# A change to a kernel

A Trainium2 kernel in Tile for eight cores. Each change is traced through the code before it is run; then its result is given, and at the end why.

## The inputs

From the reference program:

~~~python
kernel_name = 'mk_seq_postln_d1_jaxref_r8_49c361'
_drawn_inputs = setup_float32
def setup_float32(seed: int=0):
    np.random.seed(seed)
    _w = jnp.asarray
    def _L0_attn_setup():
        import jax, jax.numpy as jnp
        import numpy as np
        N_HEAD = 16
        N_EMBED = 256
        N_BLOCK = 256
        THETA = 10000.0
        def _rope_cos_sin(n_head, head_dim):
            freqs = THETA ** (-(jnp.arange(0, head_dim, 2, dtype=jnp.float32) / head_dim))
            t = jnp.arange(n_head, dtype=jnp.float32)
            ang = jnp.outer(t, freqs)
            return (jnp.cos(ang)[None, :, None, :], jnp.sin(ang)[None, :, None, :])
        def _apply_rope(x, cos, sin):
            B, H, T, hd = x.shape
            xp = x.reshape(B, H, T, hd // 2, 2)
            a, b = (xp[..., 0], xp[..., 1])
            out = jnp.stack([a * cos - b * sin, a * sin + b * cos], axis=-1)
            return out.reshape(B, H, T, hd)
        key = jax.random.key(0)
        ks = jax.random.split(key, 5)
        E = N_EMBED
        x = jax.random.normal(ks[0], (2, 256, E), dtype=jnp.float32)
        s = 1.0 / np.sqrt(E)
        w_attn = jax.random.normal(ks[1], (E, 3 * E), dtype=jnp.float32) * s
        b_attn = jnp.zeros((3 * E,), dtype=jnp.float32)
        w_proj = jax.random.normal(ks[2], (E, E), dtype=jnp.float32) * s
        b_proj = jnp.zeros((E,), dtype=jnp.float32)
        return {'x': x, 'w_attn': w_attn, 'b_attn': b_attn, 'w_proj': w_proj, 'b_proj': b_proj}
    _L0_attn_in = _L0_attn_setup()
    def _L0_ffn_setup():
        import jax, jax.numpy as jnp
        import numpy as np
        D_MODEL = 256
        FFN = 512
        N_EXPERTS = 8
        TOP_K = 2
        key = jax.random.key(0)
        k1, k2, k3, k4 = jax.random.split(key, 4)
        scale = 0.02
        hidden_states = jax.random.normal(k1, (4, 128, D_MODEL), dtype=jnp.float32)
        router_w = jax.random.normal(k2, (N_EXPERTS, D_MODEL), dtype=jnp.float32) * scale
        ws = jax.random.normal(k3, (N_EXPERTS, 2 * FFN, D_MODEL), dtype=jnp.float32) * scale
        w2s = jax.random.normal(k4, (N_EXPERTS, D_MODEL, FFN), dtype=jnp.float32) * scale
        return {'hidden_states': hidden_states, 'router_w': router_w, 'ws': ws, 'w2s': w2s}
    _L0_ffn_in = _L0_ffn_setup()
    _d = {'L0_attn_x': _L0_attn_in['x'], 'L0_attn_w_attn': _L0_attn_in['w_attn'], 'L0_attn_b_attn': _L0_attn_in['b_attn'], 'L0_attn_w_proj': _L0_attn_in['w_proj'], 'L0_attn_b_proj': _L0_attn_in['b_proj'], 'L0_ffn_router_w': _L0_ffn_in['router_w'], 'L0_ffn_ws': _L0_ffn_in['ws'], 'L0_ffn_w2s': _L0_ffn_in['w2s']}
    _x0 = _d['L0_attn_x']
    _d['L0_attn_x'] = jax.random.normal(jax.random.fold_in(jax.random.key(0), 1), (4, 512, 256), dtype=_x0.dtype)
    del _x0
    return _d
def setup_float32(seed=0):
    import zlib
    import numpy as np
    out = dict(_drawn_inputs(seed))
    spreads = {'L0_attn_b_attn': (0.0, 0.751), 'L0_attn_b_proj': (0.0, 0.1)}
    factors = {'L0_ffn_router_w': 3.812, 'L0_ffn_ws': 3.319, 'L0_ffn_w2s': 3.322}
    for name, (base, spread) in spreads.items():
        noise = np.random.default_rng([zlib.crc32(name.encode()), seed]).standard_normal(out[name].shape)
        drawn = base * np.exp(spread * noise) if base else spread * noise
        out[name] = jnp.asarray(drawn.astype(out[name].dtype))
    for name, factor in factors.items():
        out[name] = (out[name] * factor).astype(out[name].dtype)
    return out
def setup_inputs():
    return {k: jnp.asarray(v).astype(jnp.bfloat16) for k, v in setup_float32(0).items()}
~~~

## The kernel

This version passes the check below.

~~~python
from contextlib import ExitStack
import concourse.bass as bass
from concourse import mybir
BF = mybir.dt.bfloat16
FH = mybir.dt.float16
F32 = mybir.dt.float32
U32 = mybir.dt.uint32
I32 = mybir.dt.int32
ALU = mybir.AluOpType
AX = mybir.AxisListType
ACTF = mybir.ActivationFunctionType
NEG = -1.0e30
EPS = 1e-5
LIM2 = 75.0 * 75.0
H, HD, E, D, T, CAP = 16, 16, 8, 256, 512, 64
def input_shard_spec():
    return {"L0_attn_x": (("core_a", "core_b"), None, None)}
def layernorm(nc, work, dst, src, mhalf):
    stats = work.tile([128, 6], F32, name="stats", tag="stats")
    mv = work.tile([128, 2], F32, name="mv", tag="mv")
    rs = work.tile([128, 1], F32, name="rs", tag="rs")
    nc.vector.bn_stats(stats[:], src)
    nc.vector.bn_aggr(mv[:], stats[:])
    nc.vector.tensor_scalar(rs[:], mv[:, 1:2], EPS, None, op0=ALU.add)
    nc.gpsimd.tensor_tensor(rs[:], rs[:], mhalf[:], op=ALU.pow)
    nc.vector.tensor_scalar(dst, src, mv[:, 0:1], rs[:], op0=ALU.subtract, op1=ALU.mult)
    return rs
class Banks:
    def __init__(self, pool, banks):
        self.pool, self.banks, self.n = pool, banks, 0
    def tile(self, shape, dtype, name, tag=None):
        bank = self.banks[self.n % len(self.banks)]
        self.n += 1
        return self.pool.tile(shape, dtype, name=f"{name}_b{bank}_{self.n}", offset=2048 * bank)
def safe_path(nc, ins, pools, g, res):
    const, work, psS, psM, psO = pools
    x, w_attn, b_attn = ins["L0_attn_x"], ins["L0_attn_w_attn"], ins["L0_attn_b_attn"]
    id_b, ones, brow, wp, rw_sb = g["id_b"], g["ones"], g["brow"], g["wp"], g["rw_sb"]
    wsT, w2T, mhalf, wa = g["wsT"], g["w2T"], g["mhalf"], g["wa"]
    x_sb = const.tile([128, 4, D], BF, name="x_sb")
    h_sp = g["h_sp"]
    for pos, blk in enumerate((h_sp, 1 - h_sp, 3 - h_sp, 2 + h_sp)):
        nc.sync.dma_start(out=x_sb[:, pos, :], in_=x[0, bass.ds(blk * 128, 128), :])
    id_f = const.tile([128, 128], F32, name="id_f")
    nc.gpsimd.tensor_copy(id_f[:], id_b[:])
    rwT = const.tile([128, 2, E], F32, name="rwT_s")
    p = psM.tile([128, 2, E], BF, name="pm", tag="pm")
    for k in range(2):
        nc.tensor.transpose(p[:, k, :], rw_sb[:, k * 128:(k + 1) * 128], id_b[0:E, 0:E])
    nc.vector.tensor_copy(rwT[:], p[:])
    wq_aug = const.tile([128, H, 32], BF, name="wq_aug")
    wk_aug = const.tile([128, H, 32], BF, name="wk_aug")
    nc.vector.memset(wq_aug[:], 0.0)
    nc.vector.memset(wk_aug[:], 0.0)
    ba = b_attn[:].rearrange("(o t h d) -> o t h d", o=1, t=3, h=H)
    nc.sync.dma_start(out=wq_aug[0:1, :, 0:HD], in_=ba[:, 0])
    nc.sync.dma_start(out=wk_aug[0:1, :, 0:HD], in_=ba[:, 1])
    dmask = const.tile([128, 128], BF, name="dmask_s")
    nc.gpsimd.memset(dmask[:], 0.0)
    nc.gpsimd.affine_select(out=dmask[:], in_=dmask[:], pattern=[[-1, 128]], base=0,
                            channel_multiplier=1, compare_op=ALU.is_ge, fill=NEG)
    iota8 = const.tile([128, E], F32, name="iota8")
    nc.gpsimd.iota(iota8[:], pattern=[[1, E]], base=0, channel_multiplier=0,
                   allow_small_or_imprecise_dtypes=True)
    nc.vector.memset(wk_aug[0:1, :, 16:17], 1.0)
    nc.vector.memset(wk_aug[32:33, :, 17:18], 1.0)
    nc.vector.memset(wk_aug[64:65, :, 18:19], 1.0)
    nc.vector.memset(wq_aug[32:33, :, 17:18], 1.0)
    nc.vector.memset(wq_aug[64:65, :, 18:19], 1.0)
    aug_k = const.tile([128, T], BF, name="aug_k")
    aug_q = const.tile([128, 2, 128], BF, name="aug_q")
    nc.vector.memset(aug_k[:], 0.0)
    nc.vector.memset(aug_q[:], 0.0)
    nc.vector.memset(aug_k[0:1, :], 1.0)
    nc.vector.memset(aug_q[0:1, :, :], 1.0)
    nc.vector.memset(aug_q[32:33, 0, :], 1.0)
    nc.vector.memset(aug_q[64:65, 1, :], 1.0)
    flag = const.tile([128, 2, 128], BF, name="flag")
    nc.vector.memset(flag[:], 0.0)
    nc.vector.memset(flag[32:33, 0, :], NEG)
    nc.vector.memset(flag[64:65, 1, :], NEG)
    h_v = g["h_v"]
    flag2 = flag[:].rearrange("p a b -> p (a b)")
    nc.vector.tensor_copy(aug_k[32:33, 128:256], flag2[32:33, bass.ds(h_v * 128, 128)])
    nc.vector.tensor_copy(aug_k[64:65, 384:512], flag2[64:65, bass.ds(h_v * 128, 128)])
    wq = const.tile([128, 2, H, 32], BF, name="wq")
    wk = const.tile([128, 2, H, 32], BF, name="wk")
    nc.vector.memset(wq[:], 0.0)
    nc.vector.memset(wk[:], 0.0)
    for k in range(2):
        nc.vector.tensor_copy(wq[:, k, :, 0:HD], wa[:, k, 0:D].rearrange("p (h d) -> p h d", h=H))
        nc.vector.tensor_copy(wk[:, k, :, 0:HD], wa[:, k, D:2 * D].rearrange("p (h d) -> p h d", h=H))
    xT = const.tile([128, 2, T], BF, name="xT_s")
    for pos in range(4):
        p = psM.tile([128, 2, 128], BF, name="pm", tag="pm")
        for k in range(2):
            nc.tensor.transpose(p[:, k, :], x_sb[:, pos, k * 128:(k + 1) * 128], id_b[:])
        nc.vector.tensor_copy(xT[:, :, pos * 128:(pos + 1) * 128], p[:])
    kT = const.tile([128, 4, T], BF, name="kT_s")
    qT = const.tile([128, 4, 2, 128], BF, name="qT_s")
    xq = xT[:].rearrange("p k (s two t) -> p k s two t", s=2, two=2)
    for c in range(4):
        p = psM.tile([128, T], F32, name="pm", tag="pm")
        for k in range(2):
            nc.tensor.matmul(p[:], wk[:, k, 4 * c:4 * c + 4, :], xT[:, k, :], start=k == 0, stop=False)
        nc.tensor.matmul(p[:], wk_aug[:, 4 * c:4 * c + 4, :], aug_k[:], start=False, stop=True)
        nc.vector.tensor_copy(kT[:, c, :], p[:])
        p = psM.tile([128, 2, 128], F32, name="pm", tag="pm")
        for k in range(2):
            nc.tensor.matmul(p[:], wq[:, k, 4 * c:4 * c + 4, :], xq[:, k, :, 0, :], start=k == 0, stop=False)
        nc.tensor.matmul(p[:], wq_aug[:, 4 * c:4 * c + 4, :], aug_q[:], start=False, stop=True)
        nc.vector.tensor_copy(qT[:, c], p[:])
    v = const.tile([128, 4, H, 17], BF, name="v_s")
    nc.vector.memset(v[:], 16.0)
    for pos in range(4):
        p = psM.tile([128, H, HD], F32, name="pm", tag="pm")
        for k in range(2):
            nc.tensor.matmul(p[:], xT[:, k, pos * 128:(pos + 1) * 128], wa[:, k, 2 * D:3 * D],
                             start=k == 0, stop=False)
        nc.tensor.matmul(p[:], ones[:], brow[:, 2 * D:3 * D], start=False, stop=True)
        nc.vector.tensor_copy(v[:, pos, :, 0:HD], p[:])
    def attention(s):
        n = 2 * (s + 1)
        diag = 2 * s
        negm = work.tile([128, H, 32], BF, name="negm", tag="negm")
        nc.vector.memset(negm[:], 0.0)
        qa = work.tile([128, 4, 128], BF, name="qa", tag="qa")
        o = psO.tile([128, H, 17], F32, name="po", tag="po")
        for c in range(4):
            for half in range(2):
                p = psS.tile([128, 2, 512], F32, name="ps", tag="ps")
                for jj in range(2):
                    r = slice(32 * (2 * half + jj), 32 * (2 * half + jj) + 32)
                    nc.tensor.matmul(p[:, jj, 0:n * 128], qT[r, c, s, :], kT[r, c, 0:n * 128],
                                     start=True, stop=True)
                for jj in range(2):
                    nc.tensor.matmul(p[:, jj, diag * 128:(diag + 1) * 128], id_b[:], dmask[:],
                                     start=False, stop=True, skip_group_check=True)
                hh = 4 * c + 2 * half
                nc.vector.tensor_reduce(negm[:, hh:hh + 2, 16:17], p[:, :, 0:n * 128], axis=AX.X,
                                        op=ALU.max, negate=True)
            p = psM.tile([128, 128], BF, name="pm", tag="pm")
            nc.tensor.transpose(p[:], negm[:, 4 * c:4 * c + 4, :], id_b[:])
            nc.vector.tensor_tensor(qa[:, c, :], p[:], qT[:, c, s, :], op=ALU.add)
        for c in range(4):
            for half in range(2):
                p = psS.tile([128, 2, 512], F32, name="ps", tag="ps")
                for b in range(n):
                    for jj in range(2):
                        r = slice(32 * (2 * half + jj), 32 * (2 * half + jj) + 32)
                        nc.tensor.matmul(p[:, jj, b * 128:(b + 1) * 128], kT[r, c, b * 128:(b + 1) * 128],
                                         qa[r, c, :], start=True, stop=True)
                hh = 4 * c + 2 * half
                pT = work.tile([128, 2, 4, 128], BF, name="pT_s", tag="pT_s")
                nc.scalar.activation(pT[:, :, 0:n, :].rearrange("p h b q -> p h (b q)"), p[:, :, 0:n * 128], ACTF.Exp)
                nc.gpsimd.affine_select(out=pT[:, :, diag, :], in_=pT[:, :, diag, :],
                                        pattern=[[0, 2], [1, 128]], base=0, channel_multiplier=-1,
                                        compare_op=ALU.is_ge, fill=0.0)
                for jj in range(2):
                    for b in range(n):
                        nc.tensor.matmul(o[:, hh + jj, :], pT[:, jj, b, :], v[:, b, hh + jj, :],
                                         start=b == 0, stop=b == n - 1)
        rec = work.tile([128, H, 1], F32, name="rec_s", tag="rec_s")
        nc.vector.reciprocal(rec[:], o[:, :, 16:17])
        on = work.tile([128, H, HD], BF, name="on_s", tag="on_s")
        nc.vector.tensor_tensor(on[:], o[:, :, 0:HD], rec[:].to_broadcast([128, H, HD]), op=ALU.mult)
        oT = work.tile([128, 2, 128], BF, name="oT_s", tag="oT_s")
        p = psM.tile([128, 2, 128], BF, name="pm", tag="pm")
        for k in range(2):
            nc.tensor.transpose(p[:, k, :], on[:, 8 * k:8 * k + 8, :], id_b[:])
        nc.vector.tensor_copy(oT[:], p[:])
        y = psM.tile([128, D], F32, name="pm", tag="pm")
        nc.tensor.matmul(y[:], id_b[:], x_sb[:, 2 * s, :], start=True, stop=False)
        nc.tensor.matmul(y[:], ones[:], brow[:, 3 * D:4 * D], start=False, stop=False)
        for k in range(2):
            nc.tensor.matmul(y[:], oT[:, k, :], wp[:, k, :], start=False, stop=k == 1)
        return y
    x2 = const.tile([128, 2, D], F32, name="x2_s")
    x2T = const.tile([128, 2, 2, 128], BF, name="x2T_s")
    comb = const.tile([128, 2, E], F32, name="comb_s")
    acc = const.tile([128, 2, D], F32, name="acc_s")
    def post(s, y):
        layernorm(nc, work, x2[:, s, :], y[:], mhalf)
        p = psM.tile([128, 2, 128], F32, name="pm", tag="pm")
        for k in range(2):
            nc.tensor.transpose(p[:, k, :], x2[:, s, k * 128:(k + 1) * 128], id_f[:])
        x2f = work.tile([128, 2, 128], F32, name="x2f_s", tag="x2f_s")
        nc.vector.tensor_copy(x2T[:, :, s, :], p[:])
        nc.vector.tensor_copy(x2f[:], p[:])
        lg = psM.tile([128, E], F32, name="pm", tag="pm")
        for k in range(2):
            nc.tensor.matmul(lg[:], x2f[:, k, :], rwT[:, k, :], start=k == 0, stop=k == 1)
        ls = work.tile([128, E], F32, name="ls_s", tag="ls_s")
        nc.vector.tensor_copy(ls[:], lg[:])
        top = work.tile([128, 8], F32, name="top_s", tag="top_s")
        idx = work.tile([128, 8], U32, name="idx_s", tag="idx_s")
        idf = work.tile([128, 2], F32, name="idf_s", tag="idf_s")
        nc.vector.max_with_indices(top[:], idx[:], ls[:])
        nc.vector.tensor_copy(idf[:], idx[:, 0:2])
        dl = work.tile([128, 1], F32, name="dl_s", tag="dl_s")
        w = work.tile([128, 2], F32, name="w_s", tag="w_s")
        nc.vector.tensor_tensor(dl[:], top[:, 0:1], top[:, 1:2], op=ALU.subtract)
        nc.scalar.activation(dl[:], dl[:], ACTF.Tanh, scale=0.5)
        nc.vector.tensor_scalar(w[:, 0:1], dl[:], 0.5, 0.5, op0=ALU.mult, op1=ALU.add)
        nc.vector.tensor_scalar(w[:, 1:2], dl[:], -0.5, 0.5, op0=ALU.mult, op1=ALU.add)
        c2 = work.tile([128, E], F32, name="c2_s", tag="c2_s")
        nc.vector.tensor_scalar(comb[:, s, :], iota8[:], idf[:, 0:1], w[:, 0:1], op0=ALU.is_equal, op1=ALU.mult)
        nc.vector.tensor_scalar(c2[:], iota8[:], idf[:, 1:2], w[:, 1:2], op0=ALU.is_equal, op1=ALU.mult)
        nc.vector.tensor_tensor(comb[:, s, :], comb[:, s, :], c2[:], op=ALU.add)
    def moe(e, s):
        p = psS.tile([128, 2, 4, 128], F32, name="ps", tag="ps")
        for gu in range(2):
            for i in range(4):
                for k in range(2):
                    nc.tensor.matmul(p[:, gu, i, :], wsT(e, k, 4 * gu + i),
                                     x2T[:, k, s, :], start=k == 0, stop=k == 1)
        sg = work.tile([128, 4, 128], BF, name="sg_s", tag="sg_s")
        nc.scalar.activation(sg[:], p[:, 0], ACTF.Silu)
        hT = work.tile([128, 4, 128], BF, name="hT_s", tag="hT_s")
        nc.vector.tensor_tensor(hT[:], p[:, 1], sg[:], op=ALU.mult)
        y = psO.tile([128, D], F32, name="po", tag="po")
        for i in range(4):
            nc.tensor.matmul(y[:], hT[:, i, :], w2T(e, i), start=i == 0, stop=i == 3)
        prev = x2[:, s, :] if e == 0 else acc[:, s, :]
        nc.vector.scalar_tensor_tensor(acc[:, s, :], y[:], comb[:, s, e:e + 1], prev, op0=ALU.mult, op1=ALU.add)
    for s in range(2):
        post(s, attention(s))
    for s in range(2):
        for e in range(E):
            moe(e, s)
    for s in range(2):
        layernorm(nc, work, res[:, s, :], acc[:, s, :], mhalf)
def kernel(tc, ins, outs):
    nc = tc.nc
    x = ins["L0_attn_x"]
    w_attn, b_attn = ins["L0_attn_w_attn"], ins["L0_attn_b_attn"]
    w_proj, b_proj = ins["L0_attn_w_proj"], ins["L0_attn_b_proj"]
    rw, ws, w2s = ins["L0_ffn_router_w"], ins["L0_ffn_ws"], ins["L0_ffn_w2s"]
    out = outs[0]
    with ExitStack() as st:
        const = st.enter_context(tc.sbuf_pool(name="const", bufs=1))
        work = st.enter_context(tc.sbuf_pool(name="work", bufs=2))
        big = st.enter_context(tc.sbuf_pool(name="big", bufs=4))
        psum = st.enter_context(tc.psum_pool(name="psum", bufs=1))
        st.enter_context(tc.manual_schedule())
        def bank(b, shape, dtype, name):
            return psum.tile(shape, dtype, name=name, offset=2048 * b)
        x_nat = const.tile([128, 4, D], BF, name="x_nat")
        nc.sync.dma_start(out=x_nat[:], in_=x[0].rearrange("(n p) d -> p n d", p=128))
        wa = const.tile([128, 2, 3 * D], BF, name="wa")
        wav = w_attn[:, :].rearrange("(k p) f -> p k f", p=128)
        nc.scalar.dma_start(out=wa[:, :, 0:2 * D], in_=wav[:, :, 0:2 * D])
        brow = const.tile([128, 4 * D], BF, name="brow")
        rw_sb = const.tile([E, D], BF, name="rw_sb")
        nc.sync.dma_start(out=rw_sb[:], in_=rw[:, :])
        wp = const.tile([128, 2, D], BF, name="wp")
        nc.sync.dma_start(out=wp[:], in_=w_proj[:, :].rearrange("(k p) f -> p k f", p=128))
        nc.gpsimd.memset(brow[:], 0.0)
        nc.scalar.dma_start(out=wa[:, :, 2 * D:3 * D], in_=wav[:, :, 2 * D:3 * D])
        nc.sync.dma_start(out=brow[0:1, 0:3 * D], in_=b_attn[:].rearrange("(o f) -> o f", o=1))
        nc.sync.dma_start(out=brow[0:1, 3 * D:4 * D], in_=b_proj[:].rearrange("(o f) -> o f", o=1))
        bv = const.tile([128, 1, D], BF, name="bv")
        bp = const.tile([128, 1, D], BF, name="bp")
        nc.scalar.dma_start(out=bv[:, 0], in_=b_attn[2 * D:3 * D].partition_broadcast(128))
        nc.scalar.dma_start(out=bp[:, 0], in_=b_proj[:].partition_broadcast(128))
        wsT_t = [const.tile([128, 2, 2048], BF, name=f"wsT{q}") for q in range(4)]
        w2T_t = [const.tile([128, 4, 512], BF, name=f"w2T{q}") for q in range(4)]
        for q in range(4):
            nc.sync.dma_start_transpose(out=wsT_t[q][:], in_=ws[2 * q:2 * q + 2].rearrange("e f d -> (e f) d"))
            nc.sync.dma_start_transpose(out=w2T_t[q][:], in_=w2s[2 * q:2 * q + 2].rearrange("e d f -> (e d) f"))
        def wsT(e, k, i):
            return wsT_t[e // 2][:, k, (e % 2) * 1024 + i * 128:(e % 2) * 1024 + (i + 1) * 128]
        def w2T(e, i):
            return w2T_t[e // 2][:, i, (e % 2) * D:(e % 2 + 1) * D]
        warm = const.tile([128, 512], BF, name="warm")
        nc.vector.memset(warm[:], 0.0)
        id_b = const.tile([128, 128], BF, name="id_b")
        nc.vector.memset(id_b[:], 1.0)
        ind = const.tile([128, 8, 16], BF, name="ind")
        nc.vector.memset(ind[:], 1.0)
        ind2 = ind[:].rearrange("p a b -> p (a b)")
        mhalf = const.tile([128, 1], F32, name="mhalf")
        nc.vector.memset(mhalf[:], -0.5)
        h_v = nc.vector.snap(nc.vector.partition_id() % 2)
        ones = const.tile([128, 128], BF, name="ones")
        nc.vector.memset(ones[:], 1.0)
        tri = const.tile([128, 128], BF, name="tri")
        nc.vector.memset(tri[:], 1.0)
        v = const.tile([128, 5, H, 17], FH, name="v")
        nc.vector.memset(v[:, 0:4, :, 16:17], 16.0)
        nc.vector.memset(v[:, 4], 0.0)
        lim = const.tile([1, 11], F32, name="lim")
        nc.vector.memset(lim[:, 0:8], float(CAP) + 0.5)
        nc.vector.memset(lim[:, 8:10], -127.5)
        nc.vector.memset(lim[:, 10:11], 256.5)
        tiny = const.tile([128, 1], F32, name="tiny")
        nc.scalar.activation(tiny[:], mhalf[:], ACTF.Exp)
        nc.gpsimd.affine_select(out=id_b[:], in_=id_b[:], pattern=[[-1, 128]], base=0,
                                channel_multiplier=1, compare_op=ALU.is_equal, fill=0.0)
        par_i = const.tile([128, 1], I32, name="par_i")
        nc.gpsimd.iota(par_i[:], pattern=[[0, 1]], base=0, channel_multiplier=1)
        nc.gpsimd.affine_select(out=ind[:], in_=ind[:], pattern=[[-16, 8], [0, 16]], base=0,
                                channel_multiplier=1, compare_op=ALU.is_ge, fill=0.0)
        nc.gpsimd.affine_select(out=ind[:], in_=ind[:], pattern=[[16, 8], [0, 16]], base=15,
                                channel_multiplier=-1, compare_op=ALU.is_ge, fill=0.0)
        id_h = const.tile([128, 128], FH, name="id_h")
        nc.gpsimd.tensor_copy(id_h[:], id_b[:])
        nc.gpsimd.affine_select(out=tri[:], in_=tri[:], pattern=[[1, 128]], base=-1,
                                channel_multiplier=-1, compare_op=ALU.is_ge, fill=0.0)
        iom = const.tile([128, CAP], BF, name="iom")
        nc.gpsimd.iota(iom[:], pattern=[[1, CAP]], base=-128, channel_multiplier=0,
                       allow_small_or_imprecise_dtypes=True)
        wpx = const.tile([128, 2, D + E], FH, name="wpx")
        nc.gpsimd.tensor_copy(wpx[:, :, 0:D], wp[:])
        h_p = nc.tensor.snap(nc.tensor.partition_id() % 2)
        d0 = bank(0, [128, 512], F32, "d0")
        for i in range(7):
            nc.tensor.matmul(d0[:], warm[:, 0:128], warm[:], start=True, stop=True)
        meo = const.tile([128, 2], F32, name="meo")
        nc.vector.tensor_scalar(par_i[:], par_i[:], 16, None, op0=ALU.bitwise_and)
        nc.vector.tensor_scalar(meo[:, 0:1], par_i[:], 8, None, op0=ALU.is_lt)
        nc.vector.tensor_scalar(meo[:, 1:2], par_i[:], 8, None, op0=ALU.is_gt)
        xT = const.tile([128, 2, T], BF, name="xT")
        px = [bank(6 + i, [128, 2, 2, 128], BF, f"px{i}") for i in range(2)]
        for n in range(4):
            for k in range(2):
                nc.tensor.transpose(px[n // 2][:, n % 2, k, :], x_nat[:, n, k * 128:(k + 1) * 128], id_b[:])
        for pos, blk in enumerate((h_v, 1 - h_v, 1 - h_v, h_v)):
            src = px[pos // 2][:, bass.ds(blk, 1)].rearrange("p o k t -> p (o k) t")
            nc.vector.tensor_copy(xT[:, :, pos * 128:(pos + 1) * 128], src)
        rst = const.tile([E, 6], F32, name="rst")
        rmv = const.tile([E, 2], F32, name="rmv")
        rwc = const.tile([E, 2, D], FH, name="rwc")
        rwf = const.tile([E, D], F32, name="rwf")
        bl = const.tile([E, 1], F32, name="bl")
        blf = const.tile([E, E], F32, name="blf")
        bld = const.tile([E, 2, E], FH, name="bld")
        def r0():
            nc.vector.bn_stats(rst[:], rw_sb[:])
            nc.vector.bn_aggr(rmv[:], rst[:])
            prod = const.tile([E, D], F32, name="prod")
            nc.vector.scalar_tensor_tensor(prod[:], rw_sb[:], rmv[:, 0:1], bp[0:E, 0, :], op0=ALU.subtract,
                                           op1=ALU.mult, accum_out=bl[:])
            nc.gpsimd.tensor_scalar(rwf[:], rw_sb[:], rmv[:, 0:1], None, op0=ALU.subtract)
            nc.gpsimd.tensor_copy(rwc[:, 0, :], rwf[:])
            nc.gpsimd.tensor_tensor(rwc[:, 1, :], rwf[:], rwc[:, 0, :], op=ALU.subtract)
            nc.gpsimd.tensor_scalar(blf[:], id_b[0:E, 0:E], bl[:], None, op0=ALU.mult)
            nc.gpsimd.tensor_copy(bld[:, 0, :], blf[:])
            nc.gpsimd.tensor_tensor(bld[:, 1, :], blf[:], bld[:, 0, :], op=ALU.subtract)
        mx = [const.tile([128, 10], BF, name=f"mx{s}") for s in range(2)]
        qz = const.tile([128, 2, 2, 2, 128], FH, name="qz")
        kT = const.tile([128, 2, T], FH, name="kT")
        sqk = const.tile([128, 2, T], BF, name="sqk")
        km2 = const.tile([128, 2], F32, name="km2")
        qm2 = const.tile([128, 2, 2], F32, name="qm2")
        pq = [bank(0, [128, 2, 128], F32, "pq0"), bank(4, [128, 2, 128], F32, "pq1")]
        pqn = [bank(1, [128, 2, 128], F32, "pqn0"), bank(5, [128, 2, 128], F32, "pqn1")]
        pk = [bank(6, [128, T], F32, "pk0"), bank(7, [128, T], F32, "pk1")]
        pkn = [bank(2, [128, T], F32, "pkn0"), bank(3, [128, T], F32, "pkn1")]
        sqq = [const.tile([128, 2, 128], BF, name=f"sqq{s}") for s in range(2)]
        sc = const.tile([128, 1], F32, name="sc")
        ok = const.tile([128, 2], F32, name="ok")
        def q_proj(s):
            for c in range(2):
                for k in range(2):
                    nc.tensor.matmul(pq[s][:, c, :], wa[:, k, 128 * c:128 * (c + 1)],
                                     xT[:, k, 256 * s:256 * s + 128], start=k == 0, stop=False)
                nc.tensor.matmul(pq[s][:, c, :], brow[:, 128 * c:128 * (c + 1)], ones[:], start=False, stop=True)
        def k_proj(c):
            for k in range(2):
                nc.tensor.matmul(pk[c][:], wa[:, k, D + 128 * c:D + 128 * (c + 1)], xT[:, k, :],
                                 start=k == 0, stop=k == 1)
        def v_proj(pv, half):
            for i in range(2):
                pos = 2 * half + i
                for k in range(2):
                    nc.tensor.matmul(pv[:, i], xT[:, k, pos * 128:(pos + 1) * 128], wa[:, k, 2 * D:3 * D],
                                     start=k == 0, stop=k == 1)
        def v_out(pv, half):
            nc.vector.tensor_tensor(v[:, 2 * half:2 * half + 2, :, 0:HD], pv[:],
                                    bv[:].rearrange("p o (h d) -> p o h d", h=H).to_broadcast([128, 2, H, HD]),
                                    op=ALU.add)
        rounds = []
        begun = [False, False]
        def qk(r_no):
            t, kap, qap, dests, diag, s = rounds[r_no]
            p = bank(2 * (r_no % 2), [128, 2, 2, 2, 128], F32, f"ps{r_no}")
            for c in range(2):
                for jj in range(2):
                    r = slice(32 * (2 * t + jj), 32 * (2 * t + jj) + 32)
                    nc.tensor.matmul(p[:, jj, c], kap(r, c), qap(r, c), start=True, stop=True)
            return p
        def ex(r_no, p):
            pT = big.tile([128, 2, 2, 2, 128], BF, name="pT", tag="pT")
            nc.scalar.activation(pT[:], p[:], ACTF.Exp, scale=sc[:] if rounds[r_no][5] else 1.0)
            if rounds[r_no][4]:
                pf = pT[:].rearrange("p a b e q -> p (a b e) q")
                nc.gpsimd.affine_select(out=pf, in_=pf, pattern=[[0, 8], [1, 128]], base=0,
                                        channel_multiplier=-1, compare_op=ALU.is_ge, fill=0.0)
            return pT
        def pv_acc(r_no, pT):
            t, kap, qap, dests, diag, _ = rounds[r_no]
            for c in range(2):
                for jj in range(2):
                    for e in range(2):
                        hh = 8 * c + 4 * t + 2 * jj + e
                        for s, vap in dests:
                            nc.tensor.matmul(o[s][:, hh, :], pT[:, jj, c, e, :], vap(hh),
                                             start=not begun[s], stop=True, skip_group_check=True)
                            begun[s] = True
        def q_of(s):
            return lambda r, c: qz[r, s, c]
        def k_of(pos):
            return lambda r, c: kT[r, c, pos * 128:(pos + 1) * 128]
        kvar = const.tile([128, 2, 128], FH, name="kvar")
        qvar = const.tile([128, 1, 512], FH, name="qvar")
        qvar4 = qvar[:].rearrange("p o (c e t) -> p (o c) e t", c=2, e=2)
        def v_var(s):
            blk = (4 - 3 * h_p, 3 + h_p)[s]
            return lambda hh: v[:, bass.ds(blk, 1), hh, :].rearrange("p o d -> p (o d)")
        def v_of(pos):
            return lambda hh: v[:, pos, hh, :]
        var = [(t, lambda r, c: kvar[r, c], lambda r, c: qvar4[r, c], [(0, v_var(0)), (1, v_var(1))], False, False) for t in range(2)]
        dgB = [(t, k_of(2), q_of(1), [(1, v_of(2))], True, False) for t in range(2)]
        for t in range(2):
            rounds.append((t, k_of(0), q_of(0), [(0, v_of(0))], True, True))
        rounds += var + dgB
        for t in range(2):
            for pos in (0, 1):
                rounds.append((t, k_of(pos), q_of(1), [(1, v_of(pos))], False, False))
        o = [None, None]
        def fill(n):
            for _ in range(n):
                nc.tensor.matmul(o[1][:], warm[:, 0:128], warm[:, 0:H * 17], start=not begun[1], stop=True,
                                 skip_group_check=True)
                begun[1] = True
        def q_sq(s):
            nc.scalar.activation(sqq[s][:], pq[s][:], ACTF.Square)
        q_proj(0)
        q_sq(0)
        q_proj(1)
        q_sq(1)
        k_proj(0)
        nc.scalar.activation(sqk[:, 0, :], pk[0][:], ACTF.Square)
        k_proj(1)
        nc.scalar.activation(sqk[:, 1, :], pk[1][:], ACTF.Square)
        r0()
        for s in range(2):
            nc.tensor.matmul(pqn[s][:], ind2, sqq[s][:], start=True, stop=True)
            nc.vector.tensor_reduce(qm2[:, s], pqn[s][:], axis=AX.X, op=ALU.max)
        for c in range(2):
            nc.tensor.matmul(pkn[c][:], ind2, sqk[:, c, :], start=True, stop=True)
            nc.vector.tensor_reduce(km2[:, c:c + 1], pkn[c][:], axis=AX.X, op=ALU.max)
        for e in range(2):
            nc.scalar.activation(qz[:, 0, :, e, :], pq[0][:], ACTF.Copy, scale=meo[:, e:e + 1])
        for ts in (slice(0, 128), slice(128, T)):
            for c in range(2):
                nc.scalar.copy(kT[:, c, ts], pk[c][:, ts])
        rwcT = const.tile([128, 2, 2, E], FH, name="rwcT")
        wpT = const.tile([128, 2, D], BF, name="wpT")
        p = bank(5, [128, 2, D], BF, "pwp")
        for k in range(2):
            for j in range(2):
                nc.tensor.transpose(p[:, j, k * 128:(k + 1) * 128], wp[:, k, j * 128:(j + 1) * 128], id_b[:])
        nc.scalar.copy(wpT[:], p[:])
        ps = {0: qk(0)}
        p = bank(6, [128, 2, 2, E], FH, "prw")
        for g in range(2):
            for k in range(2):
                nc.tensor.transpose(p[:, g, k, :], rwc[:, g, k * 128:(k + 1) * 128], id_h[0:E, 0:E])
        for c in range(2):
            nc.vector.tensor_scalar(mx[0][:, 8 + c:9 + c], km2[:, c:c + 1], qm2[:, 0, c:c + 1], LIM2,
                                    op0=ALU.mult, op1=ALU.is_le)
        cnt = bank(2, [128, 1], F32, "cnt")
        for c in range(2):
            nc.tensor.matmul(cnt[:], ones[:], mx[0][:, 8 + c:9 + c], start=c == 0, stop=c == 1)
        for c in range(2):
            nc.vector.tensor_scalar(ok[:, c:c + 1], km2[:, c:c + 1], qm2[:, 1, c:c + 1], LIM2,
                                    op0=ALU.mult, op1=ALU.is_le)
        nc.vector.tensor_scalar(sc[:], cnt[:], 255.5, None, op0=ALU.is_gt)
        nc.gpsimd.tensor_copy(mx[1][:, 8:10], ok[:])
        for c in range(2):
            nc.vector.scalar_tensor_tensor(qz[:, 1, c], pq[1][:, c, :].unsqueeze(1).to_broadcast([128, 2, 128]),
                                           ok[:, c:c + 1], meo[:].unsqueeze(2).to_broadcast([128, 2, 128]),
                                           op0=ALU.mult, op1=ALU.mult)
        ps[1] = qk(1)
        nc.vector.tensor_copy(qvar[:], qz[:].rearrange("p s c e t -> p s (c e t)")[:, bass.ds(1 - h_v, 1), :])
        nc.vector.tensor_copy(kvar[:], kT[:, :, bass.ds((3 - 2 * h_v) * 128, 128)])
        o[1] = bank(7, [128, H, 17], F32, "o1")
        fill(2)
        pv0 = bank(5, [128, 2, H, HD], F32, "pv0")
        v_proj(pv0, 0)
        pv1 = bank(4, [128, 2, H, HD], F32, "pv1")
        v_proj(pv1, 1)
        nc.vector.tensor_copy(rwcT[:], p[:])
        o[0] = bank(6, [128, H, 17], F32, "o0")
        v_out(pv0, 0)
        v_out(pv1, 1)
        xb = const.tile([128, 2, D], FH, name="xb")
        def x_own():
            for s, blk in enumerate((h_v, 3 - h_v)):
                nc.vector.tensor_tensor(xb[:, s:s + 1, :], x_nat[:, bass.ds(blk, 1), :], bp[:], op=ALU.add)
        x2h = [const.tile([128, D], FH, name=f"x2h{s}") for s in range(2)]
        frow = const.tile([1, 2, 11], F32, name="frow")
        xg = [const.tile([128, 2, E, CAP], FH, name=f"xg{s}") for s in range(2)]
        wT = [const.tile([128, 4, 128], FH, name=f"wT{s}") for s in range(2)]
        sel = [const.tile([128, E, CAP], BF, name=f"sel{s}") for s in range(2)]
        sw = [const.tile([128, E, CAP], FH, name=f"sw{s}") for s in range(2)]
        on = [const.tile([128, H, HD], FH, name=f"on{s}") for s in range(2)]
        top = [const.tile([128, 8], F32, name=f"top{s}") for s in range(2)]
        rs = [const.tile([128, 1], F32, name=f"rs{s}") for s in range(2)]
        dl = [const.tile([128, 1], F32, name=f"dl{s}") for s in range(2)]
        m1 = [const.tile([128, E], F32, name=f"m1{s}") for s in range(2)]
        mv = [const.tile([128, 2], F32, name=f"mv{s}") for s in range(2)]
        y, oT = [None, None], [None, None]
        def r1(b):
            p = bank(b, [128, 2, E], F32, "pwx")
            for k in range(2):
                for g in range(2):
                    for j in range(2):
                        nc.tensor.matmul(p[:, k, :], wpT[:, j, k * 128:(k + 1) * 128], rwcT[:, g, j, :],
                                         start=g + j == 0, stop=g + j == 2)
            nc.vector.tensor_copy(wpx[:, :, D:D + E], p[:])
        def y_pre(s, b):
            y[s] = bank(b, [128, D + E], F32, f"y{s}")
            nc.tensor.matmul(y[s][:, 0:D], id_h[:], xb[:, s, :], start=True, stop=True)
            for g in range(2):
                for k in range(2):
                    nc.tensor.matmul(y[s][:, D:D + E], xT[:, k, 256 * s:256 * s + 128], rwcT[:, g, k, :],
                                     start=False, stop=True, skip_group_check=True)
                nc.tensor.matmul(y[s][:, D:D + E], ones[0:E, :], bld[:, g, :], start=False, stop=True,
                                 skip_group_check=True)
        def c1_norm(s):
            rec = work.tile([128, H, 1], F32, name="rec", tag="rec")
            nc.vector.reciprocal(rec[:], o[s][:, :, 16:17])
            nc.vector.tensor_tensor(on[s][:], o[s][:, :, 0:HD], rec[:].to_broadcast([128, H, HD]), op=ALU.mult)
        def c2_transpose(s, b):
            p = bank(b, [128, 2, 128], FH, f"po{s}")
            for k in range(2):
                nc.tensor.transpose(p[:, k, :], on[s][:, 8 * k:8 * k + 8, :], id_h[:])
            oT[s] = work.tile([128, 2, 128], FH, name="oT", tag="oT")
            nc.vector.tensor_copy(oT[s][:], p[:])
        def c3_proj(s):
            for k in range(2):
                nc.tensor.matmul(y[s][:], oT[s][:, k, :], wpx[:, k, :], start=False, stop=True, skip_group_check=True)
            lg = y[s][:, D:D + E]
            stats = work.tile([128, 6], F32, name="stats", tag="stats")
            nc.vector.bn_stats(stats[:], y[s][:, 0:D])
            nc.vector.max(top[s][:], lg)
            nc.vector.bn_aggr(mv[s][:], stats[:])
            nc.vector.tensor_scalar(mx[s][:, 0:8], lg, top[s][:, 1:2], None, op0=ALU.is_ge)
            nc.vector.tensor_scalar(rs[s][:], mv[s][:, 1:2], EPS, None, op0=ALU.add)
            nc.gpsimd.tensor_tensor(rs[s][:], rs[s][:], mhalf[:], op=ALU.pow)
        def c4_select(s, b):
            rk = bank(b, [128, E], F32, f"rk{s}")
            nc.tensor.matmul(rk[:], tri[:], mx[s][:, 0:8], start=True, stop=True)
            pos = work.tile([128, E], BF, name="pos", tag="pos")
            nc.vector.scalar_tensor_tensor(pos[:], mx[s][:, 0:8], -128.0, rk[:], op0=ALU.mult, op1=ALU.add)
            def half(hf):
                es = slice(4 * hf, 4 * hf + 4)
                nc.vector.tensor_tensor(sel[s][:, es], pos[:, es].unsqueeze(2).to_broadcast([128, 4, CAP]),
                                        iom[:].unsqueeze(1).to_broadcast([128, 4, CAP]), op=ALU.is_equal)
            half(0)
            c4_top(s)
            nc.vector.tensor_scalar(x2h[s][:], y[s][:, 0:D], mv[s][:, 0:1], rs[s][:], op0=ALU.subtract, op1=ALU.mult)
            half(1)
        def c4_top(s):
            nc.vector.tensor_scalar(m1[s][:], y[s][:, D:D + E], top[s][:, 0:1], None, op0=ALU.is_ge)
            nc.vector.scalar_tensor_tensor(dl[s][:], top[s][:, 0:1], top[s][:, 1:2], rs[s][:],
                                           op0=ALU.subtract, op1=ALU.mult)
        pgs = {}
        def c5_gather(s, hf, b):
            es = slice(4 * hf, 4 * hf + 4)
            pg = bank(b, [128, 2, 4, CAP], F32, f"pg{s}{hf}")
            for k in range(2):
                nc.tensor.matmul(pg[:, k], x2h[s][:, k * 128:(k + 1) * 128], sel[s][:, es], start=True, stop=True)
            pgs[s, hf] = pg
        def c5_copy(s, hf):
            es = slice(4 * hf, 4 * hf + 4)
            if hf == 0:
                nc.vector.tensor_copy(xg[s][:, :, es], pgs[s, hf][:])
            else:
                nc.scalar.copy(xg[s][:, :, es], pgs[s, hf][:])
        ths = [const.tile([128, 1], F32, name=f"th{s}") for s in range(2)]
        def c6_tanh(s):
            nc.scalar.activation(ths[s][:], dl[s][:], ACTF.Tanh, scale=0.5)
        def c6_weights(s):
            th = ths[s]
            wl = work.tile([128, 1], F32, name="wl", tag="wl")
            nc.vector.tensor_scalar(wl[:], th[:], -0.5, 0.5, op0=ALU.mult, op1=ALU.add)
            cw1 = work.tile([128, E], F32, name="cw1", tag="cw1")
            nc.vector.tensor_scalar(cw1[:], m1[s][:], th[:], None, op0=ALU.mult)
            cw = work.tile([128, E], FH, name="cw", tag="cw")
            nc.vector.scalar_tensor_tensor(cw[:], mx[s][:, 0:8], wl[:], cw1[:], op0=ALU.mult, op1=ALU.add)
            nc.gpsimd.tensor_tensor(sw[s][:], sel[s][:], cw[:].unsqueeze(2).to_broadcast([128, E, CAP]), op=ALU.mult)
        def c7_flag(s, b):
            cn = bank(b, [1, 10], F32, f"cn{s}")
            nc.tensor.matmul(cn[:], ones[:, 0:1], mx[s][:], start=True, stop=True)
            nc.vector.tensor_copy(frow[:, s, 0:8], cn[:, 0:8])
            nc.vector.tensor_scalar(frow[:, s, 8:10], cn[:, 8:10], -1.0, None, op0=ALU.mult)
            nc.vector.tensor_reduce(frow[:, s, 10:11], cn[:, 0:8], axis=AX.X, op=ALU.add)
        def c8_weights(s, b):
            p = bank(b, [128, 4, 128], FH, f"pw{s}")
            for q in range(4):
                nc.tensor.transpose(p[:, q, :], sw[s][:, 2 * q:2 * q + 2, :], id_h[:])
            nc.scalar.copy(wT[s][:], p[:])
        hTs, pes = {}, {}
        def gu(s, e, b):
            p = bank(b, [128, 2, 4, CAP], F32, f"pe{s}{e}")
            for g in range(2):
                for i in range(4):
                    for k in range(2):
                        nc.tensor.matmul(p[:, g, i, :], wsT(e, k, 4 * g + i), xg[s][:, k, e, :],
                                         start=k == 0, stop=k == 1)
            pes[s, e] = p
        sgs = {}
        def si(s, e):
            sg = work.tile([128, 4, CAP], BF, name="sg", tag="sg", bufs=6)
            nc.scalar.activation(sg[:], pes[s, e][:, 0], ACTF.Silu)
            sgs[s, e] = sg
        def hm(s, e):
            hT = work.tile([128, 4, CAP], BF, name="hT", tag="hT", bufs=8)
            nc.vector.tensor_tensor(hT[:], pes[s, e][:, 1], sgs[s, e][:], op=ALU.mult)
            hTs[s, e] = hT
        def expert(s, e, b):
            gu(s, e, b)
            si(s, e)
            hm(s, e)
        yss, yes = {}, {}
        def w2(s, q, b):
            ye = bank(b, [128, D], F32, f"ye{s}{q}")
            for i in range(4):
                for e in range(2):
                    nc.tensor.matmul(ye[64 * e:64 * e + 64, :], hTs[s, 2 * q + e][:, i, :], w2T(2 * q + e, i),
                                     start=i == 0, stop=i == 3)
            yes[s, q] = ye
        def ysc(s, q):
            ys = work.tile([128, D], BF, name="ys", tag="ys", bufs=3)
            nc.scalar.copy(ys[:], yes[s, q][:])
            yss[s, q] = ys
        def combine(s, q, acc):
            nc.tensor.matmul(acc[:], wT[s][:, q, :], yss[s, q][:], start=False, stop=True, skip_group_check=True)
        fin = [const.tile([128, D], BF, name=f"fin{s}") for s in range(2)]
        allo = [const.tile([128, 8, D], BF, name=f"allo{s}") for s in range(2)]
        lst = [const.tile([128, 6], F32, name=f"lst{s}") for s in range(2)]
        lmv = [const.tile([128, 2], F32, name=f"lmv{s}") for s in range(2)]
        lrs = [const.tile([128, 1], F32, name=f"lrs{s}") for s in range(2)]
        eps = const.tile([128, 1], F32, name="eps")
        nc.vector.memset(eps[:], EPS)
        def ln2_stats(s, acc):
            nc.vector.bn_stats(lst[s][:], acc[:])
            nc.vector.bn_aggr(lmv[s][:], lst[s][:])
            if s == 0:
                nc.vector.tensor_scalar(lrs[s][:], lmv[s][:, 1:2], EPS, None, op0=ALU.add)
                nc.gpsimd.tensor_tensor(lrs[s][:], lrs[s][:], mhalf[:], op=ALU.pow)
            else:
                nc.scalar.activation(lrs[s][:], lmv[s][:, 1:2], ACTF.Abs_reciprocal_sqrt, bias=eps[:])
        def ln2_apply(s, acc):
            nc.vector.tensor_scalar(fin[s][:], acc[:], lmv[s][:, 0:1], lrs[s][:], op0=ALU.subtract, op1=ALU.mult)
        pTs = {}
        def step(r, mid=None):
            pTs[r] = ex(r, ps[r])
            if r + 2 < len(rounds):
                ps[r + 2] = qk(r + 2)
            if mid:
                mid()
            if r and rounds[r - 1][4]:
                pv_acc(r - 1, pTs[r - 1])
            if not rounds[r][4]:
                pv_acc(r, pTs[r])
        step(0)
        step(1)
        r1(5)
        step(2)
        fill(1)
        x_own()
        step(3)
        fill(1)
        c1_norm(0)
        step(4)
        y_pre(0, 5)
        c2_transpose(0, 4)
        step(5)
        c3_proj(0)
        fill(1)
        step(6)
        c4_select(0, 4)
        fill(1)
        step(7)
        fill(1)
        step(8)
        y_pre(1, 6)
        c5_gather(0, 0, 4)
        c5_copy(0, 0)
        c5_gather(0, 1, 5)
        step(9)
        c6_tanh(0)
        nc.scalar.activation(tiny[:], mhalf[:], ACTF.Silu)
        c5_copy(0, 1)
        c1_norm(1)
        gu(0, 0, 0)
        si(0, 0)
        c2_transpose(1, 7)
        gu(0, 1, 1)
        si(0, 1)
        c6_weights(0)
        hm(0, 0)
        c3_proj(1)
        gu(0, 2, 2)
        si(0, 2)
        hm(0, 1)
        gu(0, 3, 0)
        si(0, 3)
        c4_select(1, 7)
        w2(0, 0, 3)
        ysc(0, 0)
        hm(0, 2)
        gu(0, 4, 1)
        si(0, 4)
        hm(0, 3)
        c6_tanh(1)
        c5_gather(1, 0, 7)
        c5_copy(1, 0)
        c5_gather(1, 1, 5)
        c5_copy(1, 1)
        w2(0, 1, 3)
        ysc(0, 1)
        gu(0, 5, 2)
        si(0, 5)
        hm(0, 4)
        c8_weights(0, 3)
        accA = bank(4, [128, D], F32, "accA")
        nc.tensor.matmul(accA[:], id_h[:], x2h[0][:], start=True, stop=True)
        gu(1, 0, 0)
        si(1, 0)
        hm(0, 5)
        c6_weights(1)
        combine(0, 0, accA)
        combine(0, 1, accA)
        gu(1, 1, 1)
        si(1, 1)
        hm(1, 0)
        w2(0, 2, 3)
        ysc(0, 2)
        gu(1, 2, 2)
        si(1, 2)
        hm(1, 1)
        accB = bank(5, [128, D], F32, "accB")
        nc.tensor.matmul(accB[:], id_h[:], x2h[1][:], start=True, stop=True)
        gu(1, 3, 0)
        si(1, 3)
        hm(1, 2)
        combine(0, 2, accA)
        w2(1, 0, 6)
        ysc(1, 0)
        gu(0, 6, 1)
        si(0, 6)
        hm(1, 3)
        c8_weights(1, 7)
        gu(0, 7, 2)
        si(0, 7)
        hm(0, 6)
        w2(1, 1, 3)
        ysc(1, 1)
        c7_flag(0, 6)
        c7_flag(1, 6)
        over = const.tile([1, 2, 11], F32, name="over")
        nc.vector.tensor_tensor(over[:], frow[:], lim[:].unsqueeze(1).to_broadcast([1, 2, 11]), op=ALU.is_gt)
        bad = const.tile([1, 1], I32, name="bad")
        nc.vector.tensor_reduce(bad[:], over[:], axis=AX.XY, op=ALU.max)
        gu(1, 4, 0)
        si(1, 4)
        hm(0, 7)
        combine(1, 0, accB)
        combine(1, 1, accB)
        gu(1, 5, 1)
        si(1, 5)
        hm(1, 4)
        w2(0, 3, 6)
        ysc(0, 3)
        hm(1, 5)
        gu(1, 6, 2)
        si(1, 6)
        combine(0, 3, accA)
        ln2_stats(0, accA)
        hm(1, 6)
        gu(1, 7, 0)
        si(1, 7)
        w2(1, 2, 3)
        ysc(1, 2)
        hm(1, 7)
        ln2_apply(0, accA)
        combine(1, 2, accB)
        nc.scalar.activation(tiny[:], mhalf[:], ACTF.Abs_reciprocal_sqrt)
        w2(1, 3, 7)
        ysc(1, 3)
        combine(1, 3, accB)
        flag = nc.values_load(bad[0:1, 0:1], min_val=0, max_val=1)
        h_sp = nc.sync.snap(nc.sync.partition_id() % 2)
        with tc.If(flag > 0, preferred_fallthrough_block=False):
            res = const.tile([128, 2, D], FH, name="res")
            g = dict(id_b=id_b, ones=ones, brow=brow, wp=wp, rw_sb=rw_sb, wsT=wsT, w2T=w2T, mhalf=mhalf, wa=wa,
                     h_sp=h_sp, h_v=h_v)
            pools = (const, work, Banks(psum, (0, 2)), Banks(psum, (6, 7)), Banks(psum, (4,)))
            safe_path(nc, ins, pools, g, res)
            nc.vector.tensor_copy(fin[0][:], res[:, 0, :])
            nc.vector.tensor_copy(accB[:], res[:, 1, :])
        ov = out[:, :, :].rearrange("b (k p) f -> k p b f", p=128)
        with tc.collective(replica_groups=[list(range(8))], shared_outs=[a[:] for a in allo], sems=2) as cc:
            for s in range(2):
                if s == 1:
                    ln2_stats(1, accB)
                    ln2_apply(1, accB)
                cc.remote_dma_broadcast_einops(allo[s][:], fin[s][:], remote_sem=cc.sems[s], repeat="R p f -> S p R f")
            for s in range(2):
                cc.wait_inc(cc.sems[s], 16, acquire=[allo[s][:]])
        for s in range(2):
            av = allo[s][:].rearrange("p (b h) f -> h p b f", h=2)
            for hh in range(2):
                blk = hh if s == 0 else 3 - hh
                (nc.sync if s == 0 or hh == 0 else nc.scalar).dma_start(out=ov[blk], in_=av[hh])
~~~

## The check

Each version is built for the chip and then run in the instruction-level simulator with its race detector on. The run must end, and the outputs must be finite and agree with the reference within bounds. A version can fail by a data race, a semaphore race, a deadlock, NaN or inf, wrong values, a read of memory that it has not written, or a refusal by the build. The simulator fills memory that was never written with NaN and refuses most reads of bytes that still belong to an earlier tile. Tile gives a tile its slot at its first write; tiles of one tag take their slots in the order in which the code first writes them, while other ready work may be reordered; a deadlock over slots is found when the kernel is built.

## Change 1, to the kernel above

~~~diff
--- before.py
+++ after.py
@@ -312,7 +312,6 @@
                        allow_small_or_imprecise_dtypes=True)
         wpx = const.tile([128, 2, D + E], FH, name="wpx")
         nc.gpsimd.tensor_copy(wpx[:, :, 0:D], wp[:])
-        h_p = nc.tensor.snap(nc.tensor.partition_id() % 2)
         d0 = bank(0, [128, 512], F32, "d0")
         for i in range(7):
             nc.tensor.matmul(d0[:], warm[:, 0:128], warm[:], start=True, stop=True)
@@ -415,9 +414,10 @@
         kvar = const.tile([128, 2, 128], FH, name="kvar")
         qvar = const.tile([128, 1, 512], FH, name="qvar")
         qvar4 = qvar[:].rearrange("p o (c e t) -> p (o c) e t", c=2, e=2)
+        vvar = const.tile([128, 2, H * 17], FH, name="vvar")
+        vvar4 = vvar[:].rearrange("p s (h d) -> p s h d", h=H)
         def v_var(s):
-            blk = (4 - 3 * h_p, 3 + h_p)[s]
-            return lambda hh: v[:, bass.ds(blk, 1), hh, :].rearrange("p o d -> p (o d)")
+            return lambda hh: vvar4[:, s, hh, :]
         def v_of(pos):
             return lambda hh: v[:, pos, hh, :]
         var = [(t, lambda r, c: kvar[r, c], lambda r, c: qvar4[r, c], [(0, v_var(0)), (1, v_var(1))], False, False) for t in range(2)]
@@ -496,6 +496,9 @@
         o[0] = bank(6, [128, H, 17], F32, "o0")
         v_out(pv0, 0)
         v_out(pv1, 1)
+        vf = v[:].rearrange("p n h d -> p n (h d)")
+        nc.vector.tensor_copy(vvar[:, 0:1, :], vf[:, bass.ds(4 - 3 * h_v, 1), :])
+        nc.vector.tensor_copy(vvar[:, 1:2, :], vf[:, bass.ds(3 + h_v, 1), :])
         xb = const.tile([128, 2, D], FH, name="xb")
         def x_own():
             for s, blk in enumerate((h_v, 3 - h_v)):
@@ -790,7 +793,6 @@
         ysc(1, 2)
         hm(1, 7)
         ln2_apply(0, accA)
-        combine(1, 2, accB)
         nc.scalar.activation(tiny[:], mhalf[:], ACTF.Abs_reciprocal_sqrt)
         w2(1, 3, 7)
         ysc(1, 3)
@@ -803,14 +805,11 @@
                      h_sp=h_sp, h_v=h_v)
             pools = (const, work, Banks(psum, (0, 2)), Banks(psum, (6, 7)), Banks(psum, (4,)))
             safe_path(nc, ins, pools, g, res)
-            nc.vector.tensor_copy(fin[0][:], res[:, 0, :])
-            nc.vector.tensor_copy(accB[:], res[:, 1, :])
+            for s in range(2):
+                nc.gpsimd.tensor_copy(fin[s][:], res[:, s, :])
         ov = out[:, :, :].rearrange("b (k p) f -> k p b f", p=128)
         with tc.collective(replica_groups=[list(range(8))], shared_outs=[a[:] for a in allo], sems=2) as cc:
             for s in range(2):
-                if s == 1:
-                    ln2_stats(1, accB)
-                    ln2_apply(1, accB)
                 cc.remote_dma_broadcast_einops(allo[s][:], fin[s][:], remote_sem=cc.sems[s], repeat="R p f -> S p R f")
             for s in range(2):
                 cc.wait_inc(cc.sems[s], 16, acquire=[allo[s][:]])
~~~

### Trace

1. The hunks in order.
 - Hunk 1 drops `h_p`, a parity value snapped on the tensor engine.
 - Hunk 2 adds `vvar`, [128, 2, 272] float16 in `const`, and makes `v_var(s)` return `vvar4[:, s, hh, :]`.
 - Hunk 3 fills `vvar` with two vector copies out of `v`, indexed by `h_v`.
 - Hunk 4 drops `combine(1, 2, accB)`, a matmul into bank 5.
 - Hunk 5, first part, replaces the two copies at the end of the `If` body by GpSimd copies into `fin[0]` and `fin[1]`.
 - Hunk 5, second part, drops `ln2_stats(1, accB)` and `ln2_apply(1, accB)` before the second broadcast.

2. Does any line still use `h_p`? Its only reader was `blk = (4 - 3 * h_p, 3 + h_p)[s]`, which hunk 2 removes. `safe_path` receives `h_sp` and `h_v` through `g`. No name is left dangling.

3. Are the shapes of `vvar` right? `vvar4` splits 272 as 16 x 17, so `vvar4[:, s, hh, :]` is [128, 17], which matches `o[s][:, hh, :]`. The copies have a [128, 1, 272] output and input, the input from `vf`, where `v` is [128, 5, 16, 17] flattened in its last two dims. Both are float16 in SBUF, legal on the vector engine and as a matmul's moving operand. Growth is 2 x 272 x 2 = 1088 bytes per partition, small.

4. Are the indices the same as before? For parity 0, blocks are 4 - 0 = 4 and 3 + 0 = 3. For parity 1, they are 4 - 3 = 1 and 3 + 1 = 4. The removed code gave the same numbers from the tensor engine's copy of the parity. `v` has five blocks, so 4 is in range.

5. Who writes the bytes of `v` before the copies? Blocks 0 to 3, columns 0:16, come from `v_out(pv0, 0)` and `v_out(pv1, 1)`, written just above. Column 16 comes from `nc.vector.memset(v[:, 0:4, :, 16:17], 16.0)`, and block 4 from `nc.vector.memset(v[:, 4], 0.0)`. All are traced earlier, and the copies are same-engine reads after writes. The Trainium skill's VectorE page says the drain alone does not make such a read safe, but Tile tracks the dependency and emits the wait.

6. Could the matmuls read `vvar` before it is filled? The lambdas are called only in `pv_acc`, from `step(2)` and `step(3)` for the two `var` rounds. The copies are traced before `step(0)`. `rounds` is built earlier, but it holds only functions. The tensor engine's reads therefore depend on the two vector copies, and this part closes.

7. Hunk 4. `accB` is opened by an identity matmul of `x2h[1]`, then `combine(1, 0, accB)`, `combine(1, 1, accB)` and `combine(1, 3, accB)` add to it. With the removed line, the pair of experts 4 and 5 for half 1 is never added, although `w2(1, 2, 3)` and `ysc(1, 2)` still produce `yss[1, 2]`. No other line calls `combine(1, 2, ...)`. Is there a slot problem for `ys` with `bufs=3`? `yss[1, 2]` simply has no reader, so its slot is released after its write. On its own this would leave `accB` finite and wrong, provided that something reads it.

8. Who reads `accB` now? In the passing code, `ln2_stats(1, accB)` and `ln2_apply(1, accB)` inside the collective did. Both are gone, and the unchanged lines between hunks 4 and 5 (`combine(1, 3, accB)`, `flag = ...`, `h_sp = ...`, the `If`, `res`, `g`) contain no such call. `ln2_apply(0, accA)` covers only `fin[0]`. So `accB` has no reader at all, and the missing pair of step 7 never gets as far as an output.

9. Who then writes `fin[1]`? The candidates are `ln2_apply(s, acc)` with s = 1, now never called, and the new `nc.gpsimd.tensor_copy(fin[s][:], res[:, s, :])`. The latter stands inside `with tc.If(flag > 0, ...)`. The copies themselves are legal: `res` float16 and `fin` bfloat16 are both in SBUF, and GpSimd touches no PSUM there.

10. Is the branch taken on every core? `flag` is `bad`, the maximum of `over`: `frow` greater than `lim`. For expert counts the limit is 64.5. With 128 rows and two experts each, the mean is 256 / 8 = 32 per expert, so 64.5 is twice the mean. Entries 8 and 9 hold minus the number of partitions where the product of norms is within LIM2 = 5625, against -127.5, so they raise the flag only when some partition misses. A squared head norm averages about 16 x (1 + 0.56) = 25, giving 625 in a typical product, with maxima well above that. The sum entry needs more than 256 picks, which means a tie. The fast path is built to be the ordinary one, and all eight cores taking the branch is very unlikely.

11. With `flag` 0 the body is skipped. Trip s = 0 broadcasts `fin[0]`, written by `ln2_apply(0, accA)`. Trip s = 1 runs `cc.remote_dma_broadcast_einops(allo[1][:], fin[1][:], ...)` with `fin[1]` written by nothing. `fin[1]` is its own [128, 256] bfloat16 tile in `const` with one buffer, so no earlier line has filled those bytes under that name. The read is of never-written SBUF, which the simulator holds as NaN, and those bytes would go to `allo[1]` and from there to `ov[2]` and `ov[3]`.

12. Does the build stop it first? A write of `fin[1]` exists in program text, inside the branch, so the tile has a slot and a writer to depend on. No printed line shows a refusal. Semaphore counts are unchanged: two broadcasts, and `wait_inc(cc.sems[s], 16, ...)` for each, so nothing hangs.

13. Weighing. The `vvar` rewrite holds. The lost combine is hidden, since `accB` is unread. The decisive fault is that `fin[1]` gets its only write under the fallback branch, yet it is broadcast unconditionally. On any core whose flag is 0 this holds on every schedule. The forecast is a read of memory never written, with NaN in half of the output as its visible sequel should the read itself be let through.

Verdict before the run: it reads memory that it has not written, or goes out of bounds (chance of passing: 2 in 100).

### Result

The version read memory that it had not written, or went out of bounds.

~~~text
concourse.bass_interp.WorkerFailure: Worker process crashed during simulation: 1 (exit code 1), 2 (exit code 1), 3 (exit code 1), 4 (exit code 1), 6 (exit code 1), 7 (exit code 1), 8 (exit code 1)
Worker 1 raised RuntimeError: Attempt to read data for sbuf tensor fin1_358 (id: 87) accessed memory that's uninitialized
(The other workers' errors are in this exception's `raised`, and on stderr.)
~~~

## Trying a fix

Steps 9 and 11 found this fault: fin1_358 on Worker 1 is fin[1], broadcast without a write when flag is 0. A repair needs step 8's missing layernorm of accB, unconditionally before the If so the fallback can overwrite it, and step 7's lost combine.

~~~diff
--- before.py
+++ after.py
@@ -794,8 +794,11 @@
         hm(1, 7)
         ln2_apply(0, accA)
+        combine(1, 2, accB)
         nc.scalar.activation(tiny[:], mhalf[:], ACTF.Abs_reciprocal_sqrt)
         w2(1, 3, 7)
         ysc(1, 3)
         combine(1, 3, accB)
+        ln2_stats(1, accB)
+        ln2_apply(1, accB)
         flag = nc.values_load(bad[0:1, 0:1], min_val=0, max_val=1)
         h_sp = nc.sync.snap(nc.sync.partition_id() % 2)
~~~

Every core now writes fin[1] before the branch, from a complete sum in accB, and a core that takes the fallback overwrites both fin tiles from res before the broadcasts. The patch adds no tile, bank or semaphore count. Bank 5 is outside the fallback's banks 0, 2, 4, 6 and 7. The remaining risk is a fault in the vvar copies or the GpSimd copies that the crash hid, and it looks small. Chance of passing: 93 in 100.

The patched version passed the check.

The pass confirms that the fault is gone and that no other stopped the run; it was not run on a chip. The patch cures it and keeps the `vvar` rewrite and the GpSimd copies, which no run tested alone. It gives up the passing kernel's order, in which half 1's layernorm followed the first broadcast. "banks 0, 2, 4, 6 and 7" is incomplete: the fallback's `ps` tiles span two banks each, so it also uses 1 and 3, still not 5.

## Why change 1 failed

The rule that decides the case comes from the code and the message: a tile that is sent on every path needs a write on every path, and a write in a `tc.If` arm does not count when the arm is skipped. Before the change, `ln2_apply(1, accB)` stood after the `If` and ran on both paths; the arm only replaced its input.

The lost combine has its own rule: each pair's scaled output must be added before the sum is normalised.

A chip would be harmed (not run): the broadcast would push whatever bytes lay in `fin[1]` to every core, and `ov[2]` and `ov[3]` would receive them.

The trace in hindsight. The forecast was right. Step 11 decided it, with the sole write found in step 9.

One side figure in step 10 is false: "giving 625 in a typical product". `k_proj` adds no bias row, while `q_proj` adds `brow`. The squared key norm therefore averages about 16 and the query's about 25, so the product is about 400, still far under 5625. The direction of that step's conclusion stands.

Step 10's view that the branch is rarely taken was an estimate. The message bears it out for Worker 1, whose error is the one printed: there the arm had not filled `fin[1]`. Step 7's missing pair was a real second fault, hidden because `accB` had no reader. No run showed it on its own; the patched version restores the call.

To carry over. When a change moves or deletes the ordinary path's last write of a buffer and leaves a write inside a `tc.If` arm, trace the skipped arm and check that every later unconditional read still has a writer.
